# A change to a kernel

A Trainium2 kernel in raw Bass. Each change is traced through the code before it is run; then its result is given, and at the end why.

## The inputs

The reference program's inputs, by name, type and shape:

~~~text
x: float32 [64, 128, 256]
ctx_1024: float32 [64, 128, 256]
L0_attn_in_proj_w: float32 [1288, 256]
L0_attn_conv_w: float32 [768, 1, 4]
L0_attn_conv_b: float32 [768]
L0_attn_norm_w: float32 [512]
L0_attn_out_proj_w: float32 [256, 512]
L0_attn_dt_bias: float32 [8]
L0_attn_A_log: float32 [8]
L0_attn_D_param: float32 [8]
L0_xattn_Wq: float32 [256, 256]
L0_xattn_bq: float32 [256]
L0_xattn_Wk: float32 [256, 256]
L0_xattn_bk: float32 [256]
L0_xattn_Wv: float32 [256, 256]
L0_xattn_bv: float32 [256]
L0_xattn_Wo: float32 [256, 256]
L0_xattn_bo: float32 [256]
L0_ffn_wf: float32 [256, 256]
L0_ffn_uf: float32 [256, 256]
L0_ffn_bf: float32 [256]
L0_ffn_wi: float32 [256, 256]
L0_ffn_ui: float32 [256, 256]
L0_ffn_bi: float32 [256]
L0_ffn_wc: float32 [256, 256]
L0_ffn_uc: float32 [256, 256]
L0_ffn_bc: float32 [256]
L0_ffn_wo: float32 [256, 256]
L0_ffn_uo: float32 [256, 256]
L0_ffn_bo: float32 [256]
L0_ffn_in_c: float32 [256]
L1_attn_w_q: float32 [256, 256]
L1_attn_w_k: float32 [256, 64]
L1_attn_w_v: float32 [256, 64]
L1_attn_w_o: float32 [256, 256]
L1_attn_g: float32 [256]
L1_xattn_Wq: float32 [256, 256]
L1_xattn_bq: float32 [256]
L1_xattn_Wk: float32 [256, 256]
L1_xattn_bk: float32 [256]
L1_xattn_Wv: float32 [256, 256]
L1_xattn_bv: float32 [256]
L1_ffn_gate_w: float32 [8, 256]
L1_ffn_lb_bias: float32 [8]
L1_ffn_expert_gate_w: float32 [8, 128, 256]
L1_ffn_expert_up_w: float32 [8, 128, 256]
L1_ffn_expert_down_w: float32 [8, 256, 128]
L1_ffn_shared_gate_w: float32 [256, 256]
L1_ffn_shared_up_w: float32 [256, 256]
L1_ffn_shared_down_w: float32 [256, 256]
~~~

## The kernel

This version passes the check below. Parts that the changes do not touch are left out, as marked.

~~~python
from contextlib import ExitStack, contextmanager
import numpy as np
import concourse.bass as bass
from concourse import mybir
P = 128
D = 256
DI = 512
NH = 8
HD = 64
CONV = 4
XBC = DI + 2 * P
HEADS = 16
DH = 16
KV = 4
E = 8
HID = 128
EPS = 1e-5
EPS32 = float(np.finfo(np.float32).eps)
F32 = mybir.dt.float32
F32R = mybir.dt.float32r
I32 = mybir.dt.int32
ALU = mybir.AluOpType
ACT = mybir.ActivationFunctionType
AX = mybir.AxisListType
ds = bass.ds
C_ID, C_UP, C_COS, C_SIN, C_RF, C_EVEN, C_ODD, C_IOTA, C_ONE, C_3_2, C_EVEN1, C_ODD1, C_END = (
    0, 128, 256, 272, 288, 304, 305, 306, 314, 442, 443, 444, 445)
# ... lines 28 to 34 stand in the diff
    t = np.zeros((P, R_END), np.float32)
    t[:, C_ID:C_ID + P] = np.eye(P)
    t[:, C_UP:C_UP + P] = np.triu(np.ones((P, P)))
    pos = np.arange(P, dtype=np.float32)
    inv = (1.0 / np.power(np.float32(10000.0), np.arange(0, DH, 2, dtype=np.float32) / np.float32(DH))).astype(np.float32)
    ang = pos[:, None] * np.concatenate([inv, inv])[None, :]
    t[:, C_COS:C_COS + DH] = np.cos(ang)
    t[:, C_SIN:C_SIN + DH] = np.sin(ang) * np.where(np.arange(DH) < DH // 2, -1.0, 1.0)
    theta = np.power(np.float32(10000.0), (-2.0 * (np.arange(DH) // 2) / DH).astype(np.float32))
    ang = pos[:, None] * theta[None, :]
    t[:, C_RF:C_RF + DH] = np.cos(ang) + np.where(np.arange(P) % 2 == 1, -1.0, 1.0)[:, None] * np.sin(ang)
    even = (np.arange(P) // DH) % 2 == 0
    t[:, C_EVEN], t[:, C_ODD] = even * DH ** -0.5, ~even * DH ** -0.5
    t[:, C_EVEN1], t[:, C_ODD1] = even * D ** -0.5, ~even * D ** -0.5
    t[:, C_IOTA:C_IOTA + E] = E - np.arange(E)
    t[:, C_ONE:C_ONE + P] = 1.0
    t[:, C_3_2] = 1.5
    t[:, R_UP:R_UP + P] = np.triu(np.ones((P, P)), 1)
    t[:, R_SLOT] = np.arange(P)
    t[:, R_PAIR:R_PAIR + PAIRS] = np.arange(PAIRS)
    pairs = np.array([(E - 1 - j, E - 1 - i) for j in range(E) for i in range(j)])
    t[:, R_STEP:R_STEP + 2 * (PAIRS - 1)] = (D * np.diff(pairs, axis=0)).T.reshape(-1)
    t[:, R_TOK:R_TOK + TOKENS // P] = np.arange(P)[:, None] + P * np.arange(TOKENS // P)[None, :]
    return t
SIGNALS = {
    "start": """
        l1_small l1_wg l1_whi l1_wlo b_gate q_gate
        dt_loaded small_loaded halved bias_rows_ready bo2_mm start_state bv_hi bv_lo expA_ready
        w0_load0 w0_load1 w0_load2 w0_load3 w0_load4 w0_load5 w0_load6 w0_load7 w0_scaled w0_tr w0_hi w0_lo
        q_zero q_dtw q_wdt q_sums q_tr q_xT q_dt q_held q_dtT
        p_chain p_stats p_min p_act p_nd p_cum p_cumT p_kept p_stored
    """.split(),
    "layer0": """
        m_shift m_guess m_n1 m_n2 m_n3 m_n4 m_n5 m_n6 m_n7 m_n8 m_n9 m_n10 m_n11
        c_shift c_guess c_n1 c_n2 c_n3 c_n4 c_n5 c_n6 c_n7 c_n8 c_n9 c_n10 c_n11
        r_shift r_guess r_n1 r_n2 r_n3 r_n4 r_n5 r_n6 r_n7 r_n8 r_n9 r_n10 r_n11
        m_cur m_xn m_tr m_xnT m_xbc m_raw m_tap m_conv2 m_conv m_z m_ztanh m_zg m_xtanh m_xbcs
        m_xtr m_g m_xt m_xdt m_xd m_gm m_cum m_rel m_exp m_M m_y m_yx m_y2 m_ss m_seed m_rs
        m_ytr m_yhi m_ylo m_out m_x1 c_stats c_aggr c_seed c_rs c_xn c_ctx c_x1b c_tr c_hi c_lo c_q
        c_kv c_kb c_qb c_v c_rot c_cos c_qr c_qtr c_kT c_qT c_sc c_max c_exp c_ptr c_pt c_pv
        c_rec c_rinv c_rtr c_rT c_o c_ohi c_olo c_proj c_x2 r_stats r_aggr r_seed r_rs r_xn r_tr r_xnT r_fi
        r_tfi r_go r_tg r_xo r_store r_a r_b r_d blank_ready blank
    """.split(),
    "layer1": """
        s_shift s_guess s_n1 s_n2 s_n3 s_n4 s_n5 s_n6 s_n7 s_n8 s_n9 s_n10 s_n11
        d_shift d_guess d_n1 d_n2 d_n3 d_n4 d_n5 d_n6 d_n7 d_n8 d_n9 d_n10 d_n11
        g_shift g_guess g_n1 g_n2 g_n3 g_n4 g_n5 g_n6 g_n7 g_n8 g_n9 g_n10 g_n11
        w2_load0 w2_load1 w2_load2 w2_load3 w2_tr w2_hi w2_lo
        b_v b_vrow l1_bias s_xo s_u s_h s_x3 s_stats s_aggr s_seed s_rs s_xn s_tr s_hi s_lo s_qkv s_qr s_v s_qtr s_kT
        s_qT s_sc s_max s_exp s_ptr s_pt s_ptv s_pv s_rec s_rinv s_rtr s_rT s_o s_ohi s_olo s_proj s_x4
        d_stats d_aggr d_seed d_rs d_xn d_ctx d_x4b d_tr d_xcT d_qk d_vmm d_qk_sb d_v d_sc d_max
        d_nmax d_exp d_ptr d_pt d_pv d_rinv d_x5 g_stats g_aggr g_seed g_rs g_xn g_tr g_xnT g_lg
        g_sum
    """.split(),
    "route": """
        t_table t_chain t_sig t_hot t_tiles t_prefix t_rank t_sums t_tot t_owner t_ownT
    """.split(),
    "experts": """
        f_xn f_tr f_hi f_lo f_gu f_tanh f_tg f_h f_htr f_hhi f_hlo f_acc f_x6
        f_put0 f_put1 f_put2 f_put3 f_put4 f_put5 f_put6 f_put7
        k_row0 k_row1 k_row2 k_row3 k_row4 k_row5 k_row6 k_row7 k_tr k_hi k_lo k_gu k_tanh k_tg k_h k_htr k_hhi
        sp_passed pool_passed k_hlo k_acc k_y k_put0 k_put1 k_put2 k_put3 k_put4 k_put5 k_put6 k_put7
    """.split(),
}
def decoder(nc, args, xo_dram, cum_dram, table, out):
# ... lines 100 to 104 left out
    NB = x.shape[0]
    NT = NB * E
    with ExitStack() as stack:
        def sb(name, shape, dt=F32):
            return stack.enter_context(nc.sbuf_tensor(name, shape, dt))
        S = {name: stack.enter_context(nc.semaphore(name))
             for name in ["const_loaded"] + [f"x_loaded{c}" for c in range(8)]}
# ... lines 112 to 120 left out
        def past(count):
            return not isinstance(count, int) or count > 0
        def live(b):
            return not isinstance(b, int) or 0 <= b < NB
        def tile(dram, b):
            return dram[b] if isinstance(b, int) else dram[ds(b, 1)].rearrange("o t d -> t (o d)")
        def pipeline(eng, lag, step, at=None, once=None):
            for i in range(lag + 1):
                step(i)
                if i == at:
# ... lines 131 to 183 left out
        at = [0]
        def small_cols(name, n):
            col[name] = small[:, at[0]:at[0] + n]
            at[0] += n
# ... lines 188 to 372 left out
        with phase("start") as block:
# ... lines 374 to 415 left out
            def _(e):
# ... lines 417 to 466 left out
                for k in range(2):
                    last = mm3(e, small_bank[:, D:2 * D], (bvr[:, 0, k:k + 1].to_broadcast([P, P]),
                                                           bvr[:, 1, k:k + 1].to_broadcast([P, P])),
# ... lines 470 to 499 left out
            def _(e):
# ... lines 501 to 536 left out
                def of_tiles(col_):
                    return col_.unsqueeze(2).to_broadcast([P, NB, NH])
                e.wait_ge(S["q_sums"], 1)
                link(e.tensor_tensor(heads_of(ex), of_tiles(mean_all), small_bank[:, 0:NH].unsqueeze(1).to_broadcast([P, NB, NH]),
# ... lines 541 to 545 left out
                link(e.tensor_tensor(heads_of(v), heads_of(v), dtb.unsqueeze(1).to_broadcast([P, NB, NH]), ALU.add))
                link(e.tensor_scalar(ex, v, -1.0, None, ALU.mult))
                e.tensor_tensor(ex, ex, v, ALU.min).then_inc(S["p_min"], 1)
                e.tensor_scalar(small[:, 0:30], small[:, 0:30], 0.5, None, ALU.mult)
                e.tensor_scalar(gb[:, 0:4], gb[:, 0:4], 0.5, None, ALU.mult)
                e.tensor_scalar(inc, inc, 2.0, None, ALU.mult).then_inc(S["halved"], 1)
                e.tensor_scalar(nw_row, nw_row, float(np.sqrt(DI)), None, ALU.mult).then_inc(S["halved"], 1)
                e.tensor_copy(bvr[:, 0, :], bvc).then_inc(S["bv_hi"], 1)
                e.wait_ge(S["bv_hi"], 1)
                e.tensor_tensor(bvr[:, 1, :], bvc, bvr[:, 0, :].bitcast(F32), ALU.subtract).then_inc(S["bv_lo"], 1)
                e.wait_ge(S["halved"], 2)
                e.tensor_copy(d_state[:, :, :], inc.unsqueeze(2).to_broadcast([P, 2, P])).then_inc(S["start_state"], 1)
                e.wait_ge(S["l1_small"], 9 * 16)
                for k in range(2):
                    e.tensor_tensor(so_raw[:, k, k * P:k * P + P], so_raw[:, k, k * P:k * P + P], ident, ALU.add)
                for k in range(2):
                    last = e.tensor_scalar(qkv_raw[:, k, :], qkv_raw[:, k, :], gcol[:, k:k + 1], None, ALU.mult)
                last.then_inc(S["l1_wg"], 1)
                e.wait_ge(S["expA_ready"], 1)
                e.wait_ge(S["p_act"], 1)
                link(e.scalar_tensor_tensor(out=dt, in0=v, scalar=0.0, in1=nd, op0=ALU.max, op1=ALU.add))
                e.tensor_copy(tab3[:, :, 2 * NH:3 * NH], heads_of(dt))
                link(e.tensor_tensor(heads_of(nd), heads_of(dt), expA.unsqueeze(1).to_broadcast([P, NB, NH]),
                                     ALU.mult))
                e.tensor_copy(tab3[:, :, 0:NH], heads_of(nd)).then_inc(S["p_nd"], 1)
                w0[3](e, range(PAIRS_OF_X, len(jobs0)))
                e.wait_ge(S["l1_whi"], 2)
                e.tensor_tensor(w_sqkv[:, 1], qkv_raw, w_sqkv[:, 0].bitcast(F32), ALU.subtract)
                e.tensor_tensor(w_so[:, 1], so_raw, w_so[:, 0].bitcast(F32), ALU.subtract).then_inc(S["l1_wlo"], 1)
                e.wait_ge(S["bo2_mm"], 1)
                e.tensor_tensor(bo2_row, small_bank[:, D:2 * D], bo2_in, ALU.add).then_inc(S["bias_rows_ready"], 1)
                e.wait_ge(S["p_cum"], 1)
                e.tensor_copy(tab3[:, :, NH:2 * NH], heads_of(dt_bank[:, 0:NT]))
        wpos[0] = rpos[0] = 0
        m_xn_ = wk(D)
        m_xT = wk(D).rearrange("p (k t) -> p k t", k=2)
        m_raw_ = wk(XBC).rearrange("p (j t) -> p j t", t=P)
        m_acc = wk(XBC).rearrange("p (j t) -> p j t", t=P)
        m_xt_ = wk(DI)
        m_xdt_ = wk(DI)
        m_xD = m_xt_
        m_E = wk(NH * P).rearrange("p (h t) -> p h t", t=P)
        m_zg_ = wk(DI)
        m_y_ = m_raw_[:, 0:4, :].rearrange("p j t -> p (j t)")
        m_yT = wr(2 * DI).rearrange("p (s k t) -> p s k t", s=2, k=4)
        m_Gm = wk(P)
        cur = tiny[:, 0:TAB]
        c_dec, c_dt = cur[:, NH:2 * NH], cur[:, 2 * NH:3 * NH]
        m_ss_, m_xh_, m_t_, m_r_ = (tiny[:, 26 + k:27 + k] for k in range(4))
        c_cols, r_cols = stat_cols(32), stat_cols(68)
        c_xn_ = wk(D)
        c_ctx_ = wk(D)
        c_T = wr(4 * D).rearrange("p (s k t) -> p s k t", s=2, k=4)
        c_qk = wk(2 * D)
        c_rot_ = wk(2 * D)
        c_qT = wk(2 * D).rearrange("p (o k t) -> p o k t", o=2, k=2)
        c_kT_ = wk(D).rearrange("p (k t) -> p k t", k=2)
        VX = 2 * DH
        c_vx = wk(HEADS * VX)
        c_P = [wk(512), wk(512)]
        c_PT = wk(4 * 512)
        c_rT_ = wk(D)
        c_o_ = layer0_weights.enter_context(nc.sbuf_tensor("c_o_", [P, D], F32))[:, :]
# ... lines 609 to 615 stand in the diff
        def attention_stage(pre, qT, kT, vx, kv_of, Pb, PT, rT, sc_banks, pt_banks, o_bank, o_free):
            two = len(pt_banks) == 2
            pt_bank = pt_banks[0]
            def taken(e, b, g):
                if two:
                    n = 2 * b + g // 2
                    if past(n): e.wait_ge(S[pre + ("_ptv" if g % 2 else "_pt")], n)
                elif past(4 * b + g):
                    e.wait_ge(S[pre + "_pt"], 4 * b + g)
            def all_taken(e, b):
                if two:
                    e.wait_ge(S[pre + "_pt"], 2 * b + 2)
                    e.wait_ge(S[pre + "_ptv"], 2 * b + 2)
                else:
                    e.wait_ge(S[pre + "_pt"], 4 * b + 4)
            def scores(e, b, pair):
                e.wait_ge(S[pre + "_kT"], b + 1)
                e.wait_ge(S[pre + "_qT"], 2 * b + 2)
                if past(4 * b + 2 * pair): e.wait_ge(S[pre + "_exp"], 4 * b + 2 * pair)
                for blk in range(2):
                    for odd in range(2):
                        c = (2 * blk + odd) * P
                        for g in (2 * pair, 2 * pair + 1):
                            mm = e.matmul(sc_banks[g % 2][:, c:c + P], qT[32 * g:32 * g + 32, odd, blk, :],
                                          kT[32 * g:32 * g + 32, blk, :], start=True, stop=True)
                            if 2 * blk + odd == 3:
                                mm.then_inc(S[pre + "_sc"], 1)
            def maximum(e, b, g):
                e.wait_ge(S[pre + "_sc"], 4 * b + g + 1)
                e.tensor_reduce(a_nm[:, 4 * g:4 * g + 4], sc_banks[g % 2][:, :].rearrange("p (h k) -> p h k", k=P),
                                AX.X, ALU.max, negate=True).then_inc(S[pre + "_max"], 1)
            def exponents(e, b, g):
                e.wait_ge(S[pre + "_max"], 4 * b + g + 1)
                if past(4 * b + g - 1): e.wait_ge(S[pre + "_ptr"], 4 * b + g - 1)
                if g == 0 and past(b): e.wait_ge(S[pre + "_rinv"], b)
                for blk in range(2):
                    for odd in range(2):
                        h, c = head_cols(blk, odd, g), 2 * blk + odd
                        last = e.activation(Pb[g % 2][:, c * P:c * P + P], sc_banks[g % 2][:, c * P:c * P + P], ACT.Exp,
                                            bias=a_nm[:, 4 * g + c:4 * g + c + 1], accum_out=a_sum[:, h:h + 1])
                last.then_inc(S[pre + "_exp"], 1)
            def inverse(e, b):
                e.wait_ge(S[pre + "_exp"], 4 * b + 4)
                if past(b): e.wait_ge(S[pre + "_rtr"], b)
                e.reciprocal(a_ri, a_sum).then_inc(S[pre + "_rec"], 1)
                e.wait_ge(S[pre + "_rec"], b + 1)
                e.tensor_copy(a_wide.rearrange("p (h d) -> p h d", d=DH),
                              a_ri.unsqueeze(2).to_broadcast([P, HEADS, DH])).then_inc(S[pre + "_rinv"], 1)
            def turn(e, b, g):
                e.wait_ge(S[pre + "_exp"], 4 * b + g + 1)
                if g == 0:
                    e.wait_ge(S[pre + "_v"], b + 1)
                    if past(b): e.wait_ge(S[pre + "_rT"], b)
                taken(e, b, g)
                for h in range(4):
                    last = e.transpose(pt_banks[g % len(pt_banks)][:, h * P:h * P + P], Pb[g % 2][:, h * P:h * P + P], ident)
                last.then_inc(S[pre + "_ptr"], 1)
            def take(e, b, g):
                e.wait_ge(S[pre + "_ptr"], 4 * b + g + 1)
                if past(b): e.wait_ge(S[pre + "_pv"], b)
                e.activation(PT[:, 512 * g:512 * g + 512], pt_bank[:, :], ACT.Copy).then_inc(S[pre + "_pt"], 1)
            def take_by_vector(e, b, g):
                e.wait_ge(S[pre + "_ptr"], 4 * b + g + 1)
                if past(b): e.wait_ge(S[pre + "_pv"], b)
                e.tensor_copy(PT[:, 512 * g:512 * g + 512], pt_banks[-1][:, :]).then_inc(S[pre + "_ptv"], 1)
            def turn_inverse(e, b):
                e.wait_ge(S[pre + "_rinv"], b + 1)
                taken(e, b, 4)
                for blk in range(2):
                    last = e.transpose(pt_bank[:, blk * P:blk * P + P], a_wide[:, blk * P:blk * P + P], ident)
                last.then_inc(S[pre + "_rtr"], 1)
            def take_inverse(e, b):
                e.wait_ge(S[pre + "_rtr"], b + 1)
                if past(b): e.wait_ge(S[pre + "_o"], b)
                e.activation(rT, pt_bank[:, 0:D], ACT.Copy).then_inc(S[pre + "_rT"], 1)
            def values(e, b):
                all_taken(e, b)
                e.wait_ge(S[pre + "_v"], b + 1)
                if past(b): e.wait_ge(S[o_free], b)
                for blk in range(2):
                    for odd in range(2):
                        c = (2 * blk + odd) * P
                        for g in range(4):
                            v0 = kv_of(head_cols(blk, odd, g)) * VX - odd * DH
                            last = e.matmul(o_bank[32 * g:32 * g + 32, blk * P:blk * P + P], vx[:, v0:v0 + VX],
                                            PT[:, 512 * g + c:512 * g + c + P], start=odd == 0, stop=odd == 1)
                last.then_inc(S[pre + "_pv"], 1)
            def normalise(e, b, o_):
                e.wait_ge(S[pre + "_pv"], b + 1)
                e.wait_ge(S[pre + "_rT"], b + 1)
                if past(b): e.wait_ge(S[pre + "_ohi"], b)
                e.tensor_tensor(o_, o_bank[:, 0:D], rT, ALU.mult).then_inc(S[pre + "_o"], 1)
            return dict(scores=scores, maximum=maximum, exponents=exponents, inverse=inverse, turn=turn, take=take,
                        take_by_vector=take_by_vector,
                        turn_inverse=turn_inverse, take_inverse=take_inverse, values=values, normalise=normalise)
        att0 = attention_stage("c", c_qT, c_kT_, c_vx, lambda h: h, c_P, c_PT, c_rT_,
                               [bank[3], bank[4]], [bank[5]], bank[6], "c_x2")
        with phase("layer0") as block:
            @block.sync
            def _(e):
                def load_sums(b):
                    if past(b): e.wait_ge(S["m_y"], 2 * b)
                    if past(b): e.wait_ge(S["m_ss"], b)
                    src = cum_dram[b] if isinstance(b, int) else cum_dram[ds(b, 1)].rearrange("o n -> (o n)")
                    e.dma_start(m_E.rearrange("p h t -> p (h t)"), src.partition_broadcast(P))\
                        .then_inc(S["m_cum"], 16)
                def load_context(b):
                    if past(b): e.wait_ge(S["c_tr"], b)
                    e.dma_start(c_ctx_, tile(ctx, b)).then_inc(S["c_ctx"], 16)
# ... lines 725 to 730 stand in the diff
                        load_sums(b)
                    b = i - 4
                    if live(b):
                        store_output(b)
# ... lines 735 to 742 stand in the diff
                    e.wait_ge(S["m_xn"], b + 1)
                    if past(b): e.wait_ge(S["m_yx"], b)
                    for c in range(2):
                        last = e.transpose(bank[0][:, c * P:c * P + P], m_xn_[:, c * P:c * P + P], ident)
                    last.then_inc(S["m_tr"], 1)
                def m_project(b):
                    e.wait_ge(S["m_xnT"], b + 1)
                    if past(b): e.wait_ge(S["m_ylo"], b)
                    for j in range(4):
                        project32_T(e, bank[1][:, j * P:j * P + P], m_xT, w_in, DI + j * P)
                    for j in range(2):
                        last = project32_T(e, bank[0][:, j * P:j * P + P], m_xT, w_in, 2 * DI + j * P)
                    last.then_inc(S["m_xbc"], 1)
                def m_gate(b):
                    e.wait_ge(S["m_xnT"], b + 1)
                    if past(b): e.wait_ge(S["m_x1"], b)
                    project32(e, bank[2][:, :], m_xT, w_in, 2, 0, DI).then_inc(S["m_z"], 1)
                def m_tokens(b):
                    e.wait_ge(S["m_xbcs"], b + 1)
                    for j in range(4):
                        last = e.transpose(bank[1][:, j * P:j * P + P], m_acc[:, j, :], ident)
                    last.then_inc(S["m_xtr"], 1)
                    e.matmul(bank[0][:, 0:P], m_acc[:, 4, :], m_acc[:, 5, :], start=True, stop=True)\
                        .then_inc(S["m_g"], 1)
                def m_mix(b, half):
                    e.wait_ge(S["m_M"], 2 * b + 1 + half)
                    if half == 0:
                        e.wait_ge(S["m_xdt"], b + 1)
                        e.wait_ge(S["m_gm"], b + 1)
                    for h in range(4 * half, 4 * half + 4):
                        last = e.matmul(bank[0][:, h * HD:h * HD + HD], m_E[:, h, :],
                                        m_xdt_[:, h * HD:h * HD + HD], start=True, stop=True)
                    last.then_inc(S["m_y"], 1)
                def m_turn(b):
                    e.wait_ge(S["m_y2"], b + 1)
                    e.wait_ge(S["m_xt"], b + 1)
                    for c in range(4):
                        last = e.transpose(bank[1][:, c * P:c * P + P], m_y_[:, c * P:c * P + P], ident)
                    last.then_inc(S["m_ytr"], 1)
                def m_out(b):
                    e.wait_ge(S["m_ylo"], b + 1)
                    e.wait_ge(S["m_zg"], b + 1)
                    project(e, bank[2][:, 0:D], m_yT, w_out, 4, 0, D).then_inc(S["m_out"], 1)
                def c_transpose(b):
                    e.wait_ge(S["c_xn"], b + 1)
                    e.wait_ge(S["c_ctx"], 16 * (b + 1))
                    if past(4 * b): e.wait_ge(S["c_exp"], 4 * b - 1)
                    for c in range(4):
                        src = (c_xn_ if c < 2 else c_ctx_)[:, (c % 2) * P:(c % 2) * P + P]
                        last = e.transpose(bank[3][:, c * P:c * P + P], src, ident)
                    last.then_inc(S["c_tr"], 1)
                def c_project(b):
                    e.wait_ge(S["c_lo"], b + 1)
                    if past(4 * b): e.wait_ge(S["c_exp"], 4 * b)
                    if past(b): e.wait_ge(S["c_rT"], b)
                    project(e, bank[4][:, 0:D], c_T[:, :, 0:2, :], w_cq, 2, 0, D).then_inc(S["c_q"], 1)
                    project(e, bank[5][:, :], c_T[:, :, 2:4, :], w_ckv, 2, 0, 2 * D).then_inc(S["c_kv"], 1)
                def c_turn_qk(b):
                    e.wait_ge(S["c_qr"], b + 1)
                    for c in range(4):
                        last = e.transpose(bank[3][:, c * P:c * P + P], c_rot_[:, c * P:c * P + P], ident)
# ... lines 804 to 1046 left out
            def _(e):
# ... lines 1048 to 1052 left out
                def m_current(b):
                    if past(b): e.wait_ge(S["m_rel"], 2 * b)
                    if past(b): e.wait_ge(S["m_xdt"], b)
                    e.tensor_scalar(cur, tab[:, ds(b * TAB, TAB)], 1.0, None, ALU.mult).then_inc(S["m_cur"], 1)
                    e.wait_ge(S["m_cur"], b + 1)
                    if past(b): e.wait_ge(S["m_tr"], b)
                    apply_norm("m", b, m_xn_, x_res[:, ds(b * D, D)], cur[:, 3 * NH:3 * NH + 1],
# ... lines 1060 to 1090 left out
                def m_weights(b, half):
# ... lines 1092 to 1095 left out
                    e.tensor_tensor(part, part, m_Gm.unsqueeze(1).to_broadcast([P, 4, P]), ALU.mult)\
# ... lines 1097 to 1114 left out
                def m_residual(b):
                    e.wait_ge(S["m_out"], b + 1)
                    e.wait_ge(S["m_rs"], b + 1)
                    e.scalar_tensor_tensor(out=x_res[:, ds(b * D, D)], in0=bank[2][:, 0:D], scalar=m_r_, in1=x_res[:, ds(b * D, D)],
                                           op0=ALU.mult, op1=ALU.add).then_inc(S["m_x1"], 1)
                def c_norm(b):
                    e.wait_ge(S["c_rs"], b + 1)
                    if past(b): e.wait_ge(S["c_tr"], b)
                    apply_norm("c", b, c_xn_, x_res[:, ds(b * D, D)], c_cols[1][:, 0:1], c_cols[5])
# ... lines 1124 to 1128 left out
                def c_rotate(b):
                    e.wait_ge(S["c_rot"], b + 1)
                    e.tensor_tensor(c_qk.rearrange("p (h d) -> p h d", d=DH), c_qk.rearrange("p (h d) -> p h d", d=DH),
                                    const[:, C_COS:C_COS + DH].unsqueeze(1).to_broadcast([P, 2 * HEADS, DH]),
# ... lines 1133 to 1135 left out
                def c_residual(b):
                    e.wait_ge(S["c_proj"], b + 1)
                    e.wait_ge(S["c_x1b"], b + 1)
                    e.tensor_tensor(x_res[:, ds(b * D, D)], bank[6][:, D:2 * D], x_res[:, ds(b * D, D)], ALU.add).then_inc(S["c_x2"], 1)
                def r_norm(b):
                    e.wait_ge(S["r_rs"], b + 1)
                    if past(b): e.wait_ge(S["r_tr"], b)
                    apply_norm("r", b, r_xn_, x_res[:, ds(b * D, D)], r_cols[1][:, 0:1], r_cols[5])
# ... lines 1144 to 1155 left out
                def step(i):
# ... lines 1157 to 1169 left out
                    if live(b):
                        row_statistics(e, "c", b, x_res[:, ds(b * D, D)], c_cols, ("m_x1", b + 1))
# ... lines 1172 to 1176 left out
                    if live(b):
                        m_convolve(b)
                    b = i - 4
                    if live(b):
                        lo("c_o", b, c_oT[:, 1], c_o_.rearrange("p (k t) -> p k t", k=2), c_oT[:, 0])
                    b = i - 3
                    if live(b):
                        att0["maximum"](e, b, 2)
                    b = i - 1
                    if live(b):
                        m_silu(b)
                    b = i - 2
                    if live(b):
                        c_norm(b)
                    b = i - 3
                    if live(b):
                        att0["maximum"](e, b, 3)
                    b = i - 1
                    if live(b):
                        m_masked(b)
                        m_weights(b, 0)
                    b = i - 4
                    if live(b):
                        c_residual(b)
                        row_statistics(e, "r", b, x_res[:, ds(b * D, D)], r_cols, ("c_x2", b + 1))
                    b = i - 2
                    if live(b):
                        lo("c_", b, c_T[:, 1], bank[3][:, :].rearrange("p (k t) -> p k t", k=4), c_T[:, 0])
                    b = i - 3
                    if live(b):
                        att0["inverse"](e, b)
                    b = i - 1
                    if live(b):
                        m_weights(b, 1)
                        m_gate(b)
                    b = i
                    if live(b):
                        m_current(b)
                    b = i - 1
                    if live(b):
                        m_gated(b)
                    b = i - 4
                    if live(b):
                        r_norm(b)
                    b = i - 2
                    if live(b):
                        c_bias(b)
                    b = i - 1
                    if live(b):
                        m_root(b)
                        m_ylow(b)
                    b = i - 2
                    if live(b):
                        c_rotate(b)
                    b = i - 5
                    if live(b):
                        r_update(b)
                pipeline(e, 5, step)
            @block.gpsimd
            def _(e):
                e.memset(blank_end, 0.0)
                e.memset(blank, 0.0).then_inc(S["blank_ready"], 1)
# ... lines 1239 to 1250 stand in the diff
                    e.wait_ge(S["m_cur"], b + 1)
                    if past(2 * b): e.wait_ge(S["m_y"], 2 * b)
                    e.tensor_tensor(m_xdt_.rearrange("p (h d) -> p h d", d=HD), x3,
                                    c_dt.unsqueeze(2).to_broadcast([P, NH, HD]), ALU.mult).then_inc(S["m_xdt"], 1)
                    e.wait_ge(S["m_xdt"], b + 1)
                    e.tensor_tensor(m_xD.rearrange("p (h d) -> p h d", d=HD), x3,
                                    dpar.unsqueeze(2).to_broadcast([P, NH, HD]), ALU.mult).then_inc(S["m_xd"], 1)
                def rotate(b):
                    e.wait_ge(S["c_kb"], b + 1)
                    e.wait_ge(S["c_qb"], b + 1)
                    if past(b): e.wait_ge(S["c_qtr"], b)
                    e.tensor_tensor(c_rot_.rearrange("p (h o d) -> p h o d", o=2, d=DH // 2),
                                    c_qk.rearrange("p (h o d) -> p h o d", o=2, d=DH // 2)[:, :, ::-1, :],
                                    const[:, C_SIN:C_SIN + DH].rearrange("p (o d) -> p o d", o=2).unsqueeze(1)
                                    .to_broadcast([P, 2 * HEADS, 2, DH // 2]), ALU.mult).then_inc(S["c_rot"], 1)
                def add_bias(b):
                    e.wait_ge(S["c_xn"], b + 1)
                    e.tensor_tensor(x_res[:, ds(b * D, D)], x_res[:, ds(b * D, D)], bo2_row, ALU.add).then_inc(S["c_x1b"], 1)
                def newton(pre, b, xh_, t_, y_):
                    rsqrt_newton(e, pre, b, xh_, t_, y_)
                def step(i):
                    b = i - 5
                    if live(b):
                        newton("r", b, *r_cols[3:])
                    b = i - 3
                    if live(b):
                        rotate(b)
                    b = i - 2
                    if live(b):
                        newton("m", b, m_xh_, m_t_, m_r_)
                        newton("c", b, *c_cols[3:])
                        add_bias(b)
                    b = i - 1
# ... lines 1284 to 1290 stand in the diff
        w_gu = parts_view(w1r, 0, 2, 10 * 2 * P)
        w_dnp = [w[:, at:at + 10 * D].rearrange("p (j d) -> p j d", d=D) for w, at in ((w1r, 10240), (w1r, 10240 + 10 * D))]
        v_row, dbv_row = rows[:, 0:D], rows[:, D:2 * D]
        wpos[0] = rpos[0] = 0
        s_xo_ = wk(D)
        s_h_ = wk(D)
        s_xn_ = wk(D)
        s_T = wr(2 * D).rearrange("p (s k t) -> p s k t", s=2, k=2)
        NR = D + 2 * KV * DH
        s_qr_ = wk(NR)
        s_qT_ = wk(2 * D).rearrange("p (o k t) -> p o k t", o=2, k=2)
        s_kT_ = wk(P)
        s_vx = wk(KV * VX)
        s_P = [wk(512), wk(512)]
        s_PT = wk(4 * 512)
        s_rT_ = wk(D)
        s_o_ = wk(D)
        s_oT = wr(2 * D).rearrange("p (s k t) -> p s k t", s=2, k=2)
        s_cols, d_cols, g_cols = stat_cols(20), stat_cols(32), stat_cols(44)
        d_xn_ = wk(D)
        d_ctx_ = wk(D)
        d_T = wk(2 * D).rearrange("p (k t) -> p k t", k=4)
        d_qkT = wk(4 * P).rearrange("p (k t) -> p k t", k=4)
        d_v_ = wk(D)
        d_P_ = wk(P)
        d_PT = wk(P)
        d_mx, d_nm, d_sum, d_ri = (tiny[:, 56 + k:57 + k] for k in range(4))
        g_xn_ = wk(D)
        g_T = wk(D)
        g_mr = tiny[:, 60:62]
        att1 = attention_stage("s", s_qT_, s_kT_.unsqueeze(1).to_broadcast([P, 2, P]), s_vx, lambda h: h % KV,
                               s_P, s_PT, s_rT_, [bank[2], bank[3]], [bank[4], bank[7]], bank[1], "s_x4")
        spare = [wk(D) for _ in range(2)] + [work[:, WORK - 4 * NB - D:WORK - 4 * NB], rows[:, 2 * D:3 * D]]
        assert wpos[0] <= WORK - 4 * NB - D
        halves = [[r_tfi_[:, 0:2, :], r_tfi_[:, 2:4, :]], [r_tg_[:, :, :]] + [r_xo_[:, :].rearrange("p (c i) -> p c i", c=2)]]
        halves += [[a.rearrange("p (c i) -> p c i", c=2) for a in spare[k:k + 2]] for k in (0, 2)]
        def rows_of(w, r):
            return w[r * P:(r + 1) * P, :].rearrange("p (c i) -> p c i", c=2)
        def whole(w):
            return w.rearrange("(c p) i -> p c i", c=2)
        wide = []
        for x_ in range(E + 2):
            up_down = (rows_of(e_gate[x_], 0), rows_of(e_up[x_], 0)) if x_ < E else (rows_of(sh_gate, x_ - E), rows_of(sh_up, x_ - E))
            wide.append((*up_down, [w_gu[:, s, :, x_ * D:x_ * D + D].rearrange("p k (o r) -> p o k r", o=2) for s in range(2)]))
        for x_ in range(0, E, 2):
            wide.append((whole(e_down[x_]), whole(e_down[x_ + 1]),
                         [w[:, x_:x_ + 2, :].rearrange("p x (c d) -> p x c d", c=2) for w in w_dnp]))
        wide.append((rows_of(sh_down, 0), rows_of(sh_down, 1),
                     [w[:, E:E + 2, :].rearrange("p x (o d) -> p o x d", o=2) for w in w_dnp]))
        with phase("layer1") as block:
            @block.sync
            def _(e):
                e.dma_start(dbv_row, d_bv.partition_broadcast(P)).then_inc(S["l1_bias"], 16)
                def load_output(b):
                    if past(b): e.wait_ge(S["s_u"], b)
                    e.dma_start(s_xo_, tile(xo_dram, b)).then_inc(S["s_xo"], 16)
                def load_context(b):
                    if past(b): e.wait_ge(S["d_tr"], b)
                    e.dma_start(d_ctx_, tile(ctx, b)).then_inc(S["d_ctx"], 16)
                def step(i):
                    b = i
                    if live(b):
# ... lines 1353 to 1363 left out
            def _(e):
# ... lines 1365 to 1420 left out
                def g_transpose(b):
                    e.wait_ge(S["g_xn"], b + 1)
                    if past(b): e.wait_ge(S["g_lg"], b)
                    e.wait_ge(S["d_qk_sb"], min(b + 3, NB) if isinstance(b, int) else b + 3)
# ... lines 1425 to 1583 left out
            def _(e):
# ... lines 1585 to 1595 left out
                def s_join(b):
                    e.wait_ge(S["s_h"], b + 1)
                    e.tensor_tensor(x_res[:, ds(b * D, D)], s_h_, x_res[:, ds(b * D, D)], ALU.add).then_inc(S["s_x3"], 1)
                    stats("s", b, x_res[:, ds(b * D, D)], s_cols, ("s_x3", b + 1), 1.0 + EPS32, EPS * EPS32)
# ... lines 1600 to 1604 left out
                def s_rotary(b):
# ... lines 1606 to 1608 left out
                    e.tensor_tensor(s_qr_[:, 0:D].rearrange("p (h d) -> p h d", d=DH),
                                    bank[0][:, 0:D].rearrange("p (h d) -> p h d", d=DH),
                                    rf.unsqueeze(1).to_broadcast([P, HEADS, DH]), ALU.mult).then_inc(S["s_qr"], 1)
                    for r in range(2):
                        n = D + r * KV * DH
                        last = e.tensor_tensor(s_qr_[:, n:n + KV * DH].rearrange("p (h d) -> p h d", d=DH),
                                               bank[0][:, D:D + KV * DH].rearrange("p (h d) -> p h d", d=DH),
                                               rf.unsqueeze(1).to_broadcast([P, KV, DH]), ALU.mult)
                    last.then_inc(S["s_qr"], 1)
                def s_residual(b):
                    e.wait_ge(S["s_proj"], b + 1)
                    e.wait_ge(S["s_xn"], b + 1)
                    e.tensor_tensor(x_res[:, ds(b * D, D)], bank[1][:, D:2 * D], x_res[:, ds(b * D, D)], ALU.add).then_inc(S["s_x4"], 1)
                    stats("d", b, x_res[:, ds(b * D, D)], d_cols, ("s_x4", b + 1))
# ... lines 1623 to 1629 left out
                def d_residual(b):
# ... lines 1631 to 1636 left out
                    e.scalar_tensor_tensor(out=x_res[:, ds(b * D, D)], in0=bank[6][:, 0:D], scalar=d_ri,
                                           in1=x_res[:, ds(b * D, D)], op0=ALU.mult, op1=ALU.add).then_inc(S["d_x5"], 1)
                    stats("g", b, x_res[:, ds(b * D, D)], g_cols, ("d_x5", b + 1))
                def g_norm(b):
                    e.wait_ge(S["g_rs"], b + 1)
                    e.tensor_scalar(tab[:, ds(b * TAB + 3 * NH, 1)], g_cols[1][:, 0:1], 1.0, None, ALU.mult)
                    e.tensor_scalar(tab[:, ds(b * TAB + 3 * NH + 1, 1)], g_cols[5], 1.0, None, ALU.mult)
                    normed("g", b, g_xn_, x_res[:, ds(b * D, D)], g_cols, "g_tr", b)
                def g_logits(b):
                    e.wait_ge(S["g_sum"], b + 1)
                    e.tensor_tensor(tab[:, ds(b * TAB, E)], bank[5][:, D:D + E], lbb, ALU.add).then_inc(S["g_lg"], 1)
# ... lines 1648 to 1651 left out
                def step(i):
                    b = i - 2
                    if live(b):
                        normed("s", b, s_xn_, x_res[:, ds(b * D, D)], s_cols, "s_tr", b)
# ... lines 1656 to 1693 left out
                    if live(b):
                        normed("d", b, d_xn_, x_res[:, ds(b * D, D)], d_cols, "d_tr", b)
# ... lines 1696 to 1715 left out
            def _(e):
# ... lines 1717 to 1719 left out
                def add_bias(b):
                    e.wait_ge(S["d_xn"], b + 1)
                    e.tensor_tensor(x_res[:, ds(b * D, D)], x_res[:, ds(b * D, D)], dbv_row, ALU.add).then_inc(S["d_x4b"], 1)
# ... lines 1723 to 1757 left out
        owner = rows[0:1, 0:2 * SLOTS].bitcast(I32)
        logits = tab3[:, :, 0:E]
        SPARE = 16 * PAIRS
        with phase("route") as block:
# ... lines 1762 to 1765 left out
            def _(e):
# ... lines 1767 to 1782 left out
                for c in range(2):
                    last = e.transpose(bank[6][0:1, c * P:c * P + SLOTS], t_owner[0:SLOTS, c:c + 1], ident[0:SLOTS, 0:SLOTS])
# ... lines 1785 to 1789 left out
            def _(e):
# ... lines 1791 to 1796 left out
                def wide(a):
                    return a.unsqueeze(2).to_broadcast([P, NB, E])
                def across(a):
                    return a.unsqueeze(1).to_broadcast([P, NB, E])
# ... lines 1801 to 1823 left out
                e.tensor_tensor(t_hot, t_id.unsqueeze(2).to_broadcast([P, NB, PAIRS]),
                                r_pair.unsqueeze(1).to_broadcast([P, NB, PAIRS]), ALU.is_equal).then_inc(S["t_hot"], 1)
                e.wait_ge(S["t_tiles"], 1)
                link(e.tensor_scalar(t_tiles[0:NB], bank[7][0:NB, SPARE:SPARE + PAIRS], 1.0, None, ALU.mult))
                e.tensor_tensor(t_prod[0:NB], r_up[0:NB, 0:NB].unsqueeze(2).to_broadcast([NB, NB, PAIRS]),
                                t_tiles[0:NB].unsqueeze(1).to_broadcast([NB, NB, PAIRS]), ALU.mult).then_inc(S["t_prefix"], 1)
# ... lines 1830 to 1837 left out
                for g in range(4):
                    of = slice(16 * g, 16 * g + 16)
                    e.scalar_tensor_tensor(out=t_prod[:, of], in0=t_start.unsqueeze(1).to_broadcast([P, 16, PAIRS]),
# ... lines 1841 to 1847 left out
                link(e.tensor_tensor(t_gone, r_slot.to_broadcast([P, PAIRS]), t_ends[5][:, HALF:], ALU.is_ge))
# ... lines 1849 to 1868 left out
                for c in range(2):
                    e.tensor_scalar(owner.rearrange("p (s c) -> p c s", c=2)[:, c], bank[6][0:1, c * P:c * P + SLOTS],
                                    float(D * (E - 2 + c)), None, ALU.add)
        wpos[0] = rpos[0] = 0
        f_row = wk(8 * ROW).rearrange("p (r d) -> p r d", r=8)
# ... lines 1874 to 1882 left out
        def rounds(e, n, ring, lag, step, ahead=None):
            first = -(-(lag + ring) // ring) * ring
            def one(h, k):
                def stage(back, do):
# ... lines 1887 to 1889 left out
                    if not isinstance(h, int) or 0 <= i < n:
# ... lines 1891 to 1901 left out
        def used(count, n):
            return not isinstance(count, int) or count >= n
        RF, RK = 8, 8
        LF, LK = 5, 7
        with phase("experts") as block:
            @block.sync
            def _(e):
                for r in range(RF):
                    e.wait_ge(S[f"f_put{r}"], 16 * (NB // RF))
                def load(i, r, turn):
# ... lines 1912 to 1914 left out
                    src = slots.rearrange("(s p) d -> s p d", p=P)
                    src = src[i] if isinstance(i, int) else src[ds(i, 1)].rearrange("o p d -> p (o d)")
                    e.dma_start(k_row[:, r, :], src).then_inc(S[f"k_row{r}"], 16)
                rounds(e, SLOTS, RK, LK, lambda stage: stage(0, load))
                for r in range(RK):
                    e.wait_ge(S[f"k_put{r}"], 16 * len(range(r, SLOTS, RK)))
            @block.tensor
            def _(e):
# ... lines 1923 to 1964 left out
                def columns(h, k):
                    first = RK * h + k - 6
                    a, z = (first, first + 6) if not isinstance(h, int) else (max(first, 0), min(first + 6, SLOTS))
                    if isinstance(h, int) and a >= z:
                        return
                    n = 2 * 6 if not isinstance(h, int) else 2 * (z - a)
                    got = nc.values_load_multi_w_load_instructions(
                        owner[0:1, ds(2 * a, n)], engines=[mybir.EngineType.PE], min_val=0, max_val=(E - 1) * D,
                        skip_runtime_bounds_check_because="an expert's number times D")[1]
                    skip = 0 if not isinstance(h, int) else a - first
                    for m, value in enumerate(got):
                        column[(k - 6 + skip + m // 2) % RK, m % 2] = value
                def k_up(i, r, turn):
# ... lines 1978 to 1980 left out
                    for x_ in range(2):
                        of = ds(column[r, x_], 2 * P)
                        for k in range(2):
                            last = mm3(e, bank[q][:, 2 * P * x_:2 * P * x_ + 2 * P], (f_T[q][:, 0, k, :], f_T[q][:, 1, k, :]),
                                       (w_gu[:, 0, k, of], w_gu[:, 1, k, of]), k == 0, k == 1)
# ... lines 1986 to 1993 left out
                def k_down(i, r, turn):
# ... lines 1995 to 1997 left out
                    for x_ in range(2):
                        of = ds(column[r, x_], D)
                        last = mm3(e, bank[4 + q][:, 0:D], (f_hT[q][:, 0, x_, :], f_hT[q][:, 1, x_, :]),
                                   (w_dn2[0][:, of], w_dn2[1][:, of]), x_ == 0, x_ == 1)
# ... lines 2002 to 2007 left out
                rounds(e, SLOTS, RK, LK, slot, columns)
            @block.scalar
            def _(e):
# ... lines 2011 to 2055 left out
                rounds(e, SLOTS, RK, LK, slot)
            @block.vector
            def _(e):
                def norm(i, r, turn):
                    if used(i, RF):
                        e.wait_ge(S[f"f_put{r}"], 16 * turn)
                    e.tensor_scalar(f_row[:, r, 0:D], x_res[:, ds(i * D, D)], tab[:, ds(i * TAB + 3 * NH, 1)],
                                    tab[:, ds(i * TAB + 3 * NH + 1, 1)], ALU.subtract, ALU.mult)
                    src = where[:, i] if isinstance(i, int) else where[:, ds(i, 1)].rearrange("p o f -> p (o f)")
                    e.tensor_copy(f_row[:, r, 2 * D:ROW].bitcast(I32), src.bitcast(I32)).then_inc(S["f_xn"], 1)
# ... lines 2066 to 2085 left out
                def finish(i, r, turn):
                    e.wait_ge(S["f_acc"], i + 1)
                    e.tensor_tensor(f_row[:, r, D:2 * D], bank[4 + r % 2][:, 0:D], x_res[:, ds(i * D, D)], ALU.add)\
# ... lines 2089 to 2129 left out
                rounds(e, SLOTS, RK, LK, slot)
            @block.gpsimd
            def _(e):
                last_slot, last_token = e.to_reg(SLOTS * P - 1), e.to_reg(TOKENS - 1)
                def scatter(i, r, turn):
                    e.wait_ge(S["f_x6"], i + 1)
                    e.sem_inc(S["pool_passed"], 1)
                    e.indirect_dma_start(slots, bass.IndirectOffsetOnAxis(f_row[:, r, 2 * D + 3:ROW].bitcast(I32), 0),
# ... lines 2138 to 2145 left out
                rounds(e, SLOTS, RK, LK, lambda stage: stage(7, spread))
# ... lines 2147 to 2157 left out
def kernel(**inputs):
# ... lines 2159 to 2163 left out
    for name in _INS:
        a = _np.ascontiguousarray(inputs[name])
        arrays[f"in_{name}"] = a
        args.append(nc.dram_tensor(f"in_{name}", a.shape, mybir.dt.from_np(a.dtype), kind="ExternalInput").ap())
    shape = arrays["in_x"].shape
    out = nc.dram_tensor("out_dram", shape, F32, kind="ExternalOutput").ap()
    xo = nc.dram_tensor("recurrence_out", shape, F32, kind="Internal").ap()
    table = nc.inline_tensor(constant_table(), name="constant_table").ap()
    cum = nc.dram_tensor("decay_sums", (shape[0], NH * P), F32, kind="Internal").ap()
# ... lines 2173 to 2175 left out
~~~

## The check

Each version is built for the chip and then run in the instruction-level simulator with its race detector on. The run must end, and the outputs must be finite and agree with the reference within bounds. A version can fail by a data race, a semaphore race, a deadlock, NaN or inf, wrong values, a read of memory that it has not written, or a refusal by the build. The simulator fills memory that was never written with NaN and refuses most reads of bytes that still belong to an earlier tile. The race detector takes semaphore waits and drains, with what follows from them, as order. Queue order serves between TensorE's matmuls and transposes, except in the row-tile case below; on another engine it does not order a compute instruction's write after an earlier compute instruction's read, whatever the distance. It also counts as data races, when nothing orders them, two engines on one PSUM bank and 32-partition quadrant, reads included; two matmuls from different row tiles of one tiling mode into one bank and quadrant; and two Pool instructions in which different Q7 cores both read or both write the same 16 partitions, the cores being counted from each operand's start partition. A wait on an engine's compute instruction covers its earlier compute instructions. Most reads of SBUF or PSUM bytes last written under another tensor's name are refused, padding included.

## Change 1, to the kernel above

~~~diff
--- before.py
+++ after.py
@@ -28,7 +28,6 @@
 TOKENS = 64 * P
 PAIRS = E * (E - 1) // 2
 SLOTS = (TOKENS + PAIRS * (P - 1)) // P
-BLANKS = 4 * -(-SLOTS // 4)
 R_UP, R_SLOT, R_PAIR, R_STEP, R_TOK, R_END = np.cumsum([C_END, P, 1, PAIRS, 2 * PAIRS, TOKENS // P]).tolist()
 ROW = 2 * D + 4
 def constant_table():
@@ -609,7 +608,7 @@
         c_oT = wr(2 * D).rearrange("p (s k t) -> p s k t", s=2, k=2)
         r_xn_ = wk(D)
         r_T = wk(D).rearrange("p (k t) -> p k t", k=2)
-        slots = nc.dram_tensor("pair_rows", (BLANKS * P, ROW), F32, kind="Internal").ap()
+        slots = nc.dram_tensor("pair_rows", (SLOTS * P, ROW), F32, kind="Internal").ap()
         blank, blank_end = wk(D), wk(4)
         def head_cols(blk, odd, g):
             return blk * NH + 2 * g + odd
@@ -725,6 +724,13 @@
                 def store_output(b):
                     e.wait_ge(S["r_xo"], b + 1)
                     e.dma_start(tile(xo_dram, b), r_xo_[:, :]).then_inc(S["r_store"], 16)
+                def blank_rows(b):
+                    n = SLOTS * P // NB
+                    rows_b = slots[0:NB * n].rearrange("(b p s) d -> b p s d", b=NB, p=n // 2)
+                    rows_b = rows_b[b] if isinstance(b, int) else rows_b[ds(b, 1)].rearrange("o p s d -> p (o s) d")
+                    for at, n_, of in ((0, D, blank), (2 * D, 4, blank_end)):
+                        e.dma_start(rows_b[:, :, at:at + n_], of[0:n // 2].unsqueeze(1).to_broadcast([n // 2, 2, n_]))\
+                            .then_inc(S["blank"], 16)
                 def step(i):
                     b = i
                     if live(b):
@@ -735,8 +741,13 @@
                     b = i
                     if live(b):
                         load_context(b)
+                    b = i
+                    if live(b):
+                        blank_rows(b)
+                e.wait_ge(S["blank_ready"], 2)
                 pipeline(e, 4, step)
                 e.wait_ge(S["r_store"], 16 * NB)
+                e.wait_ge(S["blank"], 2 * 16 * NB)
             @block.tensor
             def _(e):
                 def m_transpose(b):
@@ -1239,12 +1250,6 @@
                 e.wait_ge(S["blank_ready"], 1)
                 e.iota(blank_end[:, 2:3].bitcast(I32), [[0, 1]], base=TOKENS, channel_multiplier=1)\
                     .then_inc(S["blank_ready"], 1)
-                e.wait_ge(S["blank_ready"], 2)
-                for k in range(4):
-                    rows_k = slots.rearrange("(s k p) d -> k p s d", k=4, p=P)[k]
-                    for at, n, of in ((0, D, blank), (D, D, blank), (2 * D, 4, blank_end)):
-                        e.dma_start(rows_k[:, :, at:at + n], of.unsqueeze(1).to_broadcast([P, BLANKS // 4, n]))\
-                            .then_inc(S["blank"], 16)
                 def scale_tokens(b):
                     x3 = m_xt_.rearrange("p (h d) -> p h d", d=HD)
                     e.wait_ge(S["m_xt"], b + 1)
@@ -1284,7 +1289,6 @@
                     if live(b):
                         scale_tokens(b)
                 pipeline(e, 5, step)
-                e.wait_ge(S["blank"], 12 * 16)
         layer0_weights.close()
         epos[0] = EXTRA
         w1r = sb("w1r", [P, 10240 + 2 * 10 * D], F32R)
~~~

### Trace

1. Hunks in the diff's order.
- Header: `BLANKS` is removed.
- `slots` shrinks from `BLANKS * P` to `SLOTS * P` rows of `ROW` floats.
- layer0 sync gains `blank_rows(b)`. It issues two DMAs per b from `blank` and `blank_end` into `slots`, and each adds 16 to `S["blank"]`.
- The sync step calls `blank_rows(i)`. A wait on `blank_ready` at 2 goes in front of the pipeline, and a wait on `blank` at `2 * 16 * NB` goes after it.
- Pool loses its wait on `blank_ready` at 2 and its twelve fill DMAs. These covered three column ranges: `(0, D)`, `(D, D)` and `(2 * D, 4)`.
- Pool loses its final wait on `blank` at 192.

2. Sizes. `TOKENS` is 64*128 = 8192 and `PAIRS` is 8*7/2 = 28. `SLOTS` is (8192 + 28*127)//128 = 11748//128 = 91. The old `BLANKS` was 4*23 = 92, so the old DRAM tensor had 11776 rows and the new one has 11648. `ROW` is 2*256+4 = 516. Does anything visible reach rows 11648 and up? The load uses `slots.rearrange("(s p) d -> s p d", p=P)` and loops over `SLOTS`, so its last row is 11647. The scatter register holds `SLOTS * P - 1` = 11647. The smaller tensor suffices.

3. Row coverage, with NB = 64 as `TOKENS` implies. `n = SLOTS * P // NB` is 11648//64 = 182, with no remainder, and `n // 2` is 91. The view is (64, 91, 2, 516). Trip b=0 covers rows 0..181, b=31 covers 5642..5823, and b=63 covers 11466..11647. Each row is covered once, with neither a gap nor an overlap between trips. For a loop value of b, `rows_b[ds(b, 1)]` is [1,91,2,516] and becomes [91,2,516]. That matches the integer case.

4. DMA legality. The destination is [91, 2, 256], then [91, 2, 4], with steps 1032, 516 and 1. The source is `of[0:n // 2].unsqueeze(1).to_broadcast(...)`: dim 0 is 91 partitions, the middle step is 0, and the last dim is contiguous. Partitions come from dim 0 alone, as required. The Trainium skill's DMA page allows a source to repeat and forbids a destination that does, and the destination here names each element once. Dtypes are F32 on both sides, so sync needs no cast. As written, both outer sizes are 91, and the largest divisor up to 16 gives 13 engines; the sequencer supplies the remaining increments. The descriptor count is small, and the operands close as legal.

5. Are `blank` and `blank_end` ready when sync reads them? Pool issues `e.memset(blank_end, 0.0)`, then `e.memset(blank, 0.0).then_inc(S["blank_ready"], 1)`, waits for 1, then issues the iota with another increment. Sync has `e.wait_ge(S["blank_ready"], 2)` before any fill. Value 2 needs both increments, and the wait covers the earlier Pool memset too. Pool's wait at 1 depends on nothing from sync, so no cycle forms. This closes.

6. Semaphore counting. There are 64 trips of 2 DMAs adding 16, which gives 2048. The only new wait on `blank` is for `2 * 16 * NB` = 2048, the complete total, so no intermediate value is used to identify one DMA. Completion out of order is harmless. The old Pool wait for 192 went with its twelve DMAs. No other printed line waits on `blank`, and this closes too.

7. Can the fill race with another access? The two DMAs of one trip write columns 0..255 and 512..515. Trips write different rows, and layer0 does not otherwise use `slots` in the printed lines. Sync cannot leave layer0 before all 2048 increments arrive. The scatter comes two phases later, and `phase` is left out, but the wait sits inside the block as the removed one did. The sources have their own `wk(D)` and `wk(4)` areas and are only read after step 5. No race is shown.

8. The column range is the remaining difference. The new tuple is `((0, D, blank), (2 * D, 4, blank_end))`. Who writes columns 256..511 of a row that no token occupies? Formerly `(D, D, blank)` did. The expert scatter sends whole `f_row` entries, whose middle is written by `finish` into `f_row[:, r, D:2 * D]`, but only to the rows of tokens. There are 8192 such rows against 11648, so at least 3456 rows receive no middle columns from any printed line.

9. Are those bytes read? Sync in experts executes `e.dma_start(k_row[:, r, :], src)`, where `src` is `slots` reshaped to 128 full rows of 516 floats. It has no column restriction. Over i = 0..90 it reads all 11648 rows, so it reads at least 3456*256 floats that were never written. Trip 0 may consist only of token rows, depending on routing. Some trip meets a blank row with certainty, because the count is independent of the schedule.

10. Can the drop of blank rows excuse this? The iota gives `TOKENS + p` as their destination and `last_token` is `TOKENS - 1`, so they are intended to be dropped at the final scatter. That protects `out`, but comes after the load and after whatever arithmetic uses the middle columns. The slot vector code between load and `spread` is left out, so where the NaN is first consumed cannot be stated. The read by the load is printed, though, and its source is NaN there.

11. The destination index changes as well. Formerly row p of a slot held 8192+p, distinct within a slot. Now rows 2q and 2q+1 of a fill trip both hold 8192+q, so one `spread` may carry duplicate indices. The DMA page's warning concerns two writes landing on one destination. These indices all exceed 8191 and should be dropped by the bound, though the arguments of `spread` are left out. Valid token indices are unaffected. No fault follows from the printed lines.

12. Weighing. Shape, coverage, readiness and counts all close. The one finding is that the middle 256 columns of at least 3456 rows lose their only writer while the load still reads entire rows. It occurs on every schedule. It should be met first as a read of never-written DRAM, ahead of any NaN in arithmetic. The outputs themselves might stay finite because of the bound, so a pass remains possible if the DMA read and later work on dropped rows are tolerated. The forecast is a failure at the slot load.

Verdict before the run: it reads memory that it has not written, or goes out of bounds (chance of passing: 36 in 100).

### Result

The version produced NaN or inf.

~~~text
NonfiniteError: pair_rows has 12544 nan elements, 18.992248062015506%
~~~

## Trying a fix

Step 8 found it and step 9 the read. 12544 elements are 49 rows times 256, the unwritten columns D to 2 * D; 18.992 percent makes the checked total 66048, one slot of 128 rows by 516. The fill must write that range again, and the final wait count it.

~~~diff
--- before.py
+++ after.py
@@ -729,5 +729,5 @@
                     rows_b = slots[0:NB * n].rearrange("(b p s) d -> b p s d", b=NB, p=n // 2)
                     rows_b = rows_b[b] if isinstance(b, int) else rows_b[ds(b, 1)].rearrange("o p s d -> p (o s) d")
-                    for at, n_, of in ((0, D, blank), (2 * D, 4, blank_end)):
+                    for at, n_, of in ((0, D, blank), (D, D, blank), (2 * D, 4, blank_end)):
                         e.dma_start(rows_b[:, :, at:at + n_], of[0:n // 2].unsqueeze(1).to_broadcast([n // 2, 2, n_]))\
                             .then_inc(S["blank"], 16)
@@ -748,5 +748,5 @@
                 pipeline(e, 4, step)
                 e.wait_ge(S["r_store"], 16 * NB)
-                e.wait_ge(S["blank"], 2 * 16 * NB)
+                e.wait_ge(S["blank"], 3 * 16 * NB)
             @block.tensor
             def _(e):
~~~

The three ranges cover all 516 columns of each of the 11648 rows, so no slot load meets NaN. The added DMA writes columns of its own and reads the zeros of blank. The full count becomes 3072, which the last wait names. The failing run already got as far as the slot rows. What remains is the larger count and the repeated dropped indices in the final scatter. Chance of passing: 90 in 100.

The patched version passed the check.

The run confirms that with the three ranges filled and 3072 awaited the slot load no longer meets NaN; the patched version was not run on a chip. The patch cures the fault and adds no order beyond counting its own DMA, and the fill stays on sync. The wait hunk was not tested alone. That the repeated indices are "dropped" is a guess, since the arguments of `spread` are left out.

## Why change 1 failed

The rule comes from the check: never-written memory is filled with NaN, and a version fails by NaN or inf or by a read of memory that it has not written. Before the change the Pool loop's `(D, D, blank)` protected the rows that no token takes.

A chip would read whatever the DRAM held. `blank_end` gives these rows indices from 8192 up, and `last_token` is 8191, which suggests that the final scatter drops them. Its arguments are left out, so harm on a chip is unclear; not run.

The trace in hindsight. The cause and place were right, but the kind of report was not. Steps 8 and 9 decided it. Step 12 and the verdict miss only in the kind of report, "as a read of never-written DRAM": the check reported it as a `NonfiniteError` on `pair_rows`. Step 12's place, "ahead of any NaN in arithmetic", fits the message, which names the DRAM buffer itself. The result settles step 12's doubt whether the check tolerates such a read; it does not. It also settles step 10's question of where the NaN is first met. Steps 10 and 11 leave open what the left-out arguments of `spread` decide. The repeated indices of step 11 are also in the patched version, which passed. Step 7 miscounts in "two phases later": the scatter is in experts, three phases after layer0, with layer1 and route between; its conclusion does not rest on that count.

To carry over. When a fill of a DRAM buffer is moved or split by columns, add up the column ranges against the full width that later loads read, and count the rows that no later write completes.
